# Macaron attention kernel: set-up moved under the manual schedule, shorter lag between the two score passes, and a separate ending for the last batch

A Trainium2 kernel in Tile, reviewed for correctness before it was run.

## The reference

~~~python
import numpy as np
import jax
import jax.numpy as jnp
def _softmax(x, axis=-1):
    return jax.nn.softmax(x, axis=axis)
def _gelu(x):
    return jax.nn.gelu(x, approximate=True)
def _silu(x):
    return jax.nn.silu(x)
def _sigmoid(x):
    return jax.nn.sigmoid(x)
def _layernorm(x, axis=-1, eps=1e-05):
    m = jnp.mean(x, axis=axis, keepdims=True)
    v = jnp.var(x, axis=axis, keepdims=True)
    return (x - m) / jnp.sqrt(v + eps)
def _scatter_add(tgt, idx, src, axis=0):
    return tgt.at[idx].add(src)
def _segment_sum(src, seg, n):
    return jax.ops.segment_sum(src, seg, n)
kernel_name = 'mk_macaron_d1_jaxref_r8_867f2d'
def setup_inputs(seed: int=0):
    np.random.seed(seed)
    _w = jnp.asarray
    def _L0_attn_setup():
        import jax, jax.numpy as jnp
        import numpy as np
        B, L, D = (2, 256, 128)
        H, HD = (16, 64)
        LD = 32
        key = jax.random.key(seed)
        ks = jax.random.split(key, 6)
        s = lambda fan_in: 1.0 / np.sqrt(fan_in)
        x_bld = jax.random.normal(ks[0], (B, L, D), dtype=jnp.float32)
        Wq = jax.random.normal(ks[1], (D, H, HD), dtype=jnp.float32) * s(D)
        Wkv_down = jax.random.normal(ks[2], (D, LD), dtype=jnp.float32) * s(D)
        Wk_up = jax.random.normal(ks[3], (LD, H, HD), dtype=jnp.float32) * s(LD)
        Wv_up = jax.random.normal(ks[4], (LD, H, HD), dtype=jnp.float32) * s(LD)
        Wout = jax.random.normal(ks[5], (H, HD, D), dtype=jnp.float32) * s(H * HD)
        return {'x_bld': x_bld, 'Wq': Wq, 'Wkv_down': Wkv_down, 'Wk_up': Wk_up, 'Wv_up': Wv_up, 'Wout': Wout}
    _L0_attn_in = _L0_attn_setup()
    def _L0_ffn_setup():
        import jax, jax.numpy as jnp
        import numpy as np
        INT4_QMAX = 7.0
        def simulate_quantize_int4(w):
            scale = jnp.max(jnp.abs(w)) / INT4_QMAX
            q = jnp.clip(jnp.round(w / scale), -8.0, 7.0)
            return q * scale
        key = jax.random.key(seed)
        k_x, k_w, k_bias, k_a, k_b = jax.random.split(key, 5)
        d_in, features, rank = (128, 128, 16)
        x = jax.random.normal(k_x, (4, 1024, d_in), dtype=jnp.float32)
        kernel = jax.random.normal(k_w, (d_in, features), dtype=jnp.float32)
        bias = jax.random.normal(k_bias, (features,), dtype=jnp.float32)
        a = jax.random.normal(k_a, (d_in, rank), dtype=jnp.float32) * (1.0 / np.sqrt(d_in))
        b = jax.random.normal(k_b, (rank, features), dtype=jnp.float32) * 0.01
        return {'x': x, 'kernel': kernel, 'bias': bias, 'a': a, 'b': b}
    _L0_ffn_in = _L0_ffn_setup()
    _d = {'L0_attn_x_bld': _L0_attn_in['x_bld'], 'L0_attn_Wq': _L0_attn_in['Wq'], 'L0_attn_Wkv_down': _L0_attn_in['Wkv_down'], 'L0_attn_Wk_up': _L0_attn_in['Wk_up'], 'L0_attn_Wv_up': _L0_attn_in['Wv_up'], 'L0_attn_Wout': _L0_attn_in['Wout'], 'L0_ffn_kernel': _L0_ffn_in['kernel'], 'L0_ffn_bias': _L0_ffn_in['bias'], 'L0_ffn_a': _L0_ffn_in['a'], 'L0_ffn_b': _L0_ffn_in['b']}
    _x0 = _d['L0_attn_x_bld']
    _d['L0_attn_x_bld'] = jax.random.normal(jax.random.fold_in(jax.random.key(seed), 1), (16, 512, 128), dtype=_x0.dtype)
    del _x0
    return _d
def reference(L0_attn_x_bld, L0_attn_Wq, L0_attn_Wkv_down, L0_attn_Wk_up, L0_attn_Wv_up, L0_attn_Wout, L0_ffn_kernel, L0_ffn_bias, L0_ffn_a, L0_ffn_b):
    def _L0_attn_ref(x_bld, Wq, Wkv_down, Wk_up, Wv_up, Wout):
        import jax, jax.numpy as jnp
        import numpy as np
        B, L, D = (2, 256, 128)
        H, HD = (16, 64)
        LD = 32
        q_blhd = jnp.einsum('bld,dhk->blhk', x_bld, Wq)
        latent_bll = jnp.einsum('bld,dc->blc', x_bld, Wkv_down)
        k_blhd = jnp.einsum('blc,chk->blhk', latent_bll, Wk_up)
        v_blhd = jnp.einsum('blc,chk->blhk', latent_bll, Wv_up)
        attn = jnp.einsum('bqhd,bkhd->bhqk', q_blhd, k_blhd) / jnp.sqrt(jnp.asarray(HD, dtype=x_bld.dtype))
        l = x_bld.shape[1]
        mask = (jnp.arange(l)[None, :] <= jnp.arange(l)[:, None])[None, None]
        neg_inf = jnp.finfo(attn.dtype).min
        attn = jax.nn.softmax(jnp.where(mask, attn, neg_inf), axis=-1)
        y_blhd = jnp.einsum('bhqk,bkhd->bqhd', attn, v_blhd)
        return jnp.einsum('bqhd,hdo->bqo', y_blhd, Wout)
    def _L0_ffn_ref(x, kernel, bias, a, b):
        import jax, jax.numpy as jnp
        import numpy as np
        INT4_QMAX = 7.0
        def simulate_quantize_int4(w):
            scale = jnp.max(jnp.abs(w)) / INT4_QMAX
            q = jnp.clip(jnp.round(w / scale), -8.0, 7.0)
            return q * scale
        w = simulate_quantize_int4(kernel)
        y = jnp.einsum('bsd,df->bsf', x, w) + bias
        lora = jnp.einsum('bsr,rf->bsf', jnp.einsum('bsd,dr->bsr', x, a), b)
        return y + lora
    x = L0_attn_x_bld
    x = x + 0.5 * _L0_ffn_ref(_layernorm(x, axis=-1), L0_ffn_kernel, L0_ffn_bias, L0_ffn_a, L0_ffn_b)
    x = x + _L0_attn_ref(_layernorm(x, axis=-1), L0_attn_Wq, L0_attn_Wkv_down, L0_attn_Wk_up, L0_attn_Wv_up, L0_attn_Wout)
    x = x + 0.5 * _L0_ffn_ref(_layernorm(x, axis=-1), L0_ffn_kernel, L0_ffn_bias, L0_ffn_a, L0_ffn_b)
    return x
_drawn_inputs = setup_inputs
def setup_inputs(seed=0):
    import zlib
    import numpy as np
    out = dict(_drawn_inputs(seed))
    spreads = {}
    factors = {'L0_ffn_a': 8.0, 'L0_ffn_b': 8.0}
    for name, (base, spread) in spreads.items():
        noise = np.random.default_rng([zlib.crc32(name.encode()), seed]).standard_normal(out[name].shape)
        drawn = base * np.exp(spread * noise) if base else spread * noise
        out[name] = jnp.asarray(drawn.astype(out[name].dtype))
    for name, factor in factors.items():
        out[name] = (out[name] * factor).astype(out[name].dtype)
    return out
~~~

## The kernel before

This version passed the check below.

~~~python
from contextlib import ExitStack
import concourse.bass as bass
import concourse.tile as tile
from concourse import bass_isa, mybir
from concourse.bass import ts
from concourse.masks import make_causal_mask, make_identity
from concourse._compat import with_exitstack
F32 = mybir.dt.float32
BF16 = mybir.dt.bfloat16
AF = mybir.ActivationFunctionType
ALU = mybir.AluOpType
AX = mybir.AxisListType
PSUM = bass.MemoryType.PSUM
P = 128
EPS = 1e-5
MASK = -1e30
ROUND = 12582912.0
@with_exitstack
def macaron_kernel(
    ctx: ExitStack,
    tc: tile.TileContext,
    x: bass.AP,
    wq_t: bass.AP,
    wkv: bass.AP,
    wk_t: bass.AP,
    wv_t: bass.AP,
    wout: bass.AP,
    ffn_w: bass.AP,
    ffn_bias: bass.AP,
    ffn_a_t: bass.AP,
    ffn_b: bass.AP,
    out: bass.AP,
):
    nc = tc.nc
    B, L, D = x.shape
    LD = wkv.shape[1]
    R = ffn_b.shape[0]
    HD = 64
    H = wq_t.shape[0] // HD
    NT = L // P
    NW = H * HD // P
    HG = P // LD
    NG = H // HG
    assert D == P and NT * P == L and L <= 512 and HG == 4 and H % HG == 0
    scale = HD**-0.5
    assert scale == 0.125
    const = ctx.enter_context(tc.tile_pool(name="const", bufs=1))
    small = ctx.enter_context(tc.tile_pool(name="small", bufs=6))
    io = ctx.enter_context(tc.tile_pool(name="io", bufs=3))
    act2 = ctx.enter_context(tc.tile_pool(name="act2", bufs=2))
    probs = ctx.enter_context(tc.tile_pool(name="probs", bufs=5))
    dram = ctx.enter_context(tc.tile_pool(name="dram", bufs=4, space=bass.MemoryType.DRAM))
    ps_x = ctx.enter_context(tc.tile_pool(name="ps_x", bufs=1, space=PSUM))
    ps_o = ctx.enter_context(tc.tile_pool(name="ps_o", bufs=1, space=PSUM))
    ps_m = ctx.enter_context(tc.tile_pool(name="ps_m", bufs=3, space=PSUM))
    nc.scalar.preload_act_table_set("natural_log_exp_and_others")
    def load_x(b):
        x_sb = io.tile([P, NT, D], F32, tag="x", name=f"x_{b}")
        nc.sync.dma_start(x_sb, x[b].rearrange("(t p) d -> p t d", p=P))
        return x_sb
    xs = {0: load_x(0)}
    w_sb = const.tile([P, D], F32, tag="w_sb", name="w_sb")
    nc.scalar.dma_start(w_sb, ffn_w)
    a_sb = const.tile([R, D], F32, tag="a_sb", name="a_sb")
    nc.scalar.dma_start(a_sb, ffn_a_t)
    b_sb = const.tile([R, D], F32, tag="b_sb", name="b_sb")
    nc.scalar.dma_start(b_sb, ffn_b)
    bias_sb = const.tile([P, D], F32, tag="bias_sb", name="bias_sb")
    nc.scalar.dma_start(bias_sb, ffn_bias.partition_broadcast(P))
    wkv_sb = const.tile([P, LD], F32, tag="wkv_sb", name="wkv_sb")
    nc.scalar.dma_start(wkv_sb, wkv)
    def load_heads(src, n, name):
        t = const.tile([P, NW, n], F32, tag=name, name=name)
        nc.sync.dma_start(t, src.rearrange("(t p) n -> p t n", p=P))
        return t
    wq_sb = load_heads(wq_t, D, "wq_sb")
    wk_sb = load_heads(wk_t, LD, "wk_sb")
    wv_sb = load_heads(wv_t, LD, "wv_sb")
    wo_sb = load_heads(wout, D, "wo_sb")
    ident = const.tile([P, P], F32, tag="ident", name="ident")
    make_identity(nc, ident)
    ident_b = const.tile([P, P], BF16, tag="ident_b", name="ident_b")
    nc.vector.tensor_copy(ident_b, ident)
    mask_w = const.tile([P, NT, P], BF16, tag="mask_w", name="mask_w")
    nc.gpsimd.memset(mask_w, 0.0)
    for h in range(HG):
        rows = slice(h * LD, (h + 1) * LD)
        nc.gpsimd.affine_select(
            mask_w[rows, :, :], mask_w[rows, :, :], pattern=[[-LD, NT], [1, P]],
            compare_op=ALU.is_ge, fill=MASK, base=0, channel_multiplier=-1,
        )
    eye_b = const.tile([P, LD], BF16, tag="eye_b", name="eye_b")
    for h in range(HG):
        rows = slice(h * LD, (h + 1) * LD)
        nc.vector.tensor_copy(eye_b[rows, :], ident[rows, ts(h, LD)])
    eye2_b = const.tile([P, 2, LD], BF16, tag="eye2_b", name="eye2_b")
    for k in range(2):
        nc.vector.tensor_copy(eye2_b[:, k, :], eye_b)
    ones_b = const.tile([P, P], BF16, tag="ones_b", name="ones_b")
    nc.vector.memset(ones_b, 1.0)
    ones_f = const.tile([P, LD], F32, tag="ones_f", name="ones_f")
    nc.vector.memset(ones_f, 1.0)
    terms = []
    for k in range(2):
        t3 = const.tile([P, NT, P], BF16, tag=f"terms{k}", name=f"terms{k}")
        nc.vector.memset(t3, 0.0)
        terms.append(t3)
    seven = const.tile([P, 1], F32, tag="seven", name="seven")
    nc.vector.memset(seven, 7.0)
    def split(v, n, name):
        c = const.tile([P, n], F32, tag=f"{name}_c", name=f"{name}_c")
        hi = const.tile([P, n], F32, tag=f"{name}_hi", name=f"{name}_hi")
        lo = const.tile([P, n], F32, tag=f"{name}_lo", name=f"{name}_lo")
        nc.vector.tensor_scalar(c, v, 4097.0, None, ALU.mult)
        nc.vector.tensor_tensor(hi, c, v, ALU.subtract)
        nc.vector.tensor_tensor(hi, c, hi, ALU.subtract)
        nc.vector.tensor_tensor(lo, v, hi, ALU.subtract)
        return hi, lo
    def divide(num, den, n, name):
        rden = const.tile([P, 1], F32, tag=f"{name}_r", name=f"{name}_r")
        nc.vector.reciprocal(rden, den)
        nden = const.tile([P, 1], F32, tag=f"{name}_n", name=f"{name}_n")
        nc.vector.tensor_scalar(nden, den, -1.0, None, ALU.mult)
        q = const.tile([P, n], F32, tag=f"{name}_q", name=f"{name}_q")
        nc.vector.tensor_scalar(q, num, rden, None, ALU.mult)
        q_hi, q_lo = split(q, n, f"{name}_sq")
        d_hi, d_lo = split(nden, 1, f"{name}_sd")
        rest = const.tile([P, n], F32, tag=f"{name}_e", name=f"{name}_e")
        nc.vector.scalar_tensor_tensor(rest, q_hi, d_hi, num, ALU.mult, ALU.add)
        nc.vector.scalar_tensor_tensor(rest, q_hi, d_lo, rest, ALU.mult, ALU.add)
        nc.vector.scalar_tensor_tensor(rest, q_lo, d_hi, rest, ALU.mult, ALU.add)
        nc.vector.scalar_tensor_tensor(rest, q_lo, d_lo, rest, ALU.mult, ALU.add)
        nc.vector.scalar_tensor_tensor(q, rest, rden, q, ALU.mult, ALU.add)
        return q
    wmax = const.tile([P, 1], F32, tag="wmax", name="wmax")
    nc.vector.tensor_reduce(wmax, w_sb, AX.X, ALU.max, apply_absolute_value=True)
    wmax_all = const.tile([P, 1], F32, tag="wmax_all", name="wmax_all")
    nc.gpsimd.partition_all_reduce(wmax_all, wmax, P, bass_isa.ReduceOp.max)
    qscale = divide(wmax_all, seven, 1, "qs")
    quant = divide(w_sb, qscale, D, "qw")
    nc.vector.tensor_scalar(quant, quant, ROUND, -ROUND, ALU.add, ALU.add)
    nc.vector.tensor_scalar(quant, quant, 7.0, -8.0, ALU.min, ALU.max)
    ab = ps_m.tile([P, 512], F32, tag="m", name="ab")
    nc.tensor.matmul(ab[:, :D], lhsT=a_sb, rhs=b_sb, start=True, stop=True)
    w_eff = const.tile([P, D], F32, tag="w_eff", name="w_eff")
    nc.vector.tensor_scalar(quant, quant, qscale, None, ALU.mult)
    nc.vector.tensor_tensor(w_eff, ab[:, :D], quant, ALU.add)
    nc.vector.tensor_scalar(w_eff, w_eff, 0.5, None, ALU.mult)
    nc.vector.tensor_scalar(bias_sb, bias_sb, 0.5, None, ALU.mult)
    wqk = const.tile([P, NW, 2, LD], F32, tag="wqk", name="wqk")
    acc = ps_x.tile([P, 2, 512], F32, tag="sx", name="wqk_ps")
    for t in range(NW):
        for r in range(2):
            rows = slice(r * HD, (r + 1) * HD)
            nc.tensor.matmul(
                acc[:, r, ts(t, LD)], lhsT=wq_sb[rows, t, :], rhs=wk_sb[rows, t, :],
                start=True, stop=True,
            )
    for r in range(2):
        nc.vector.tensor_scalar(
            wqk[:, :, r, :],
            acc[:, r, : NW * LD].rearrange("p (t c) -> p t c", c=LD),
            scale, None, ALU.mult,
        )
    wqk_flat = wqk.rearrange("p t r c -> p (t r c)")
    wvo = const.tile([P, NG, D], F32, tag="wvo", name="wvo")
    acc = ps_x.tile([P, 2, 512], F32, tag="tx", name="wvo_ps")
    for g in range(NG):
        for j in range(HG):
            t, r = divmod(g * HG + j, 2)
            rows = slice(r * HD, (r + 1) * HD)
            nc.tensor.matmul(
                acc[ts(j, LD), r, ts(g, D)], lhsT=wv_sb[rows, t, :], rhs=wo_sb[rows, t, :],
                start=True, stop=True,
            )
    for j in range(HG):
        nc.vector.tensor_copy(
            wvo[ts(j, LD), :, :],
            acc[ts(j, LD), j % 2, : NG * D].rearrange("p (g d) -> p g d", d=D),
        )
    wkv4 = const.tile([P, HG, LD], F32, tag="wkv4", name="wkv4")
    for j in range(HG):
        nc.vector.tensor_copy(wkv4[:, j, :], wkv_sb)
    wkv4_flat = wkv4.rearrange("p j c -> p (j c)")
    bias_bc = bias_sb.unsqueeze(1).to_broadcast([P, NT, D])
    def ln_stats(src, name, st, blocks):
        if "stats" not in st:
            st["stats"] = small.tile([P, NT, nc.vector.BN_STATS_DIM], F32, tag="stats", name=f"st_{name}")
            st["mv"] = small.tile([P, NT, 2], F32, tag="mv", name=f"mv_{name}")
        for t in blocks:
            nc.vector.bn_stats(st["stats"][:, t, :], src[:, t, :])
        for t in blocks:
            nc.vector.bn_aggr(st["mv"][:, t, :], st["stats"][:, t, :])
        if blocks[-1] == NT - 1:
            st["v"] = small.tile([P, NT], F32, tag="v", name=f"v_{name}")
            nc.gpsimd.tensor_scalar(st["v"], st["mv"][:, :, 1], EPS, 1.0, ALU.add, ALU.mult)
    def ln_rstd(name, st):
        v = st["v"]
        y = st["y"] = small.tile([P, NT], F32, tag="y", name=f"y_{name}")
        nc.scalar.activation(y, v, AF.Ln)
        nc.scalar.activation(y, y, AF.Exp, scale=-0.5)
        e = small.tile([P, NT], F32, tag="e", name=f"e_{name}")
        nc.gpsimd.tensor_tensor(e, y, y, ALU.mult)
        nc.gpsimd.tensor_tensor(e, e, v, ALU.mult)
        nc.gpsimd.tensor_scalar(e, e, -0.5, 1.5, ALU.mult, ALU.add)
        nc.gpsimd.tensor_tensor(y, y, e, ALU.mult)
    def ln_apply(src, name, st):
        xn = st["xn"] = act2.tile([P, NT, D], F32, tag="xn", name=f"xn_{name}")
        for t in range(NT):
            nc.vector.tensor_scalar(
                xn[:, t, :], src[:, t, :], st["mv"][:, t, 0:1], st["y"][:, t : t + 1],
                ALU.subtract, ALU.mult,
            )
    def ln_turn(name, st, tag):
        tp = ps_m.tile([P, 512], F32, tag="m", name=f"tp_{name}")
        for t in range(NT):
            nc.tensor.transpose(tp[:, ts(t, P)], st["xn"][:, t, :], ident)
        xnt = st["t"] = act2.tile([P, L], F32, tag=tag, name=f"{tag}_{name}")
        nc.scalar.copy(xnt, tp[:, :L])
    def ffn(xnt, src, name, tag, bufs):
        xb = act2.tile([P, NT, D], F32, tag="xb", name=f"xb_{name}")
        nc.gpsimd.tensor_tensor(xb, src, bias_bc, ALU.add)
        fp = ps_m.tile([P, NT, D], F32, tag="m", name=f"fp_{name}")
        for t in range(NT):
            nc.tensor.matmul(fp[:, t, :], lhsT=xnt[:, ts(t, P)], rhs=w_eff, start=True, stop=True)
        dst = io.tile([P, NT, D], F32, tag=tag, name=f"{tag}_{name}", bufs=bufs)
        nc.vector.tensor_tensor(dst, fp, xb, ALU.add)
        return dst
    def front(b, st):
        x_sb = xs.pop(b)
        if b + 1 < B:
            xs[b + 1] = load_x(b + 1)
        na, nb = f"a{b}", f"b{b}"
        a, c = {}, {}
        ln_stats(x_sb, na, a, (0, 1))
        yield
        ln_stats(x_sb, na, a, (2, 3))
        yield
        ln_rstd(na, a)
        yield
        ln_apply(x_sb, na, a)
        yield
        ln_turn(na, a, "xnt")
        yield
        yield
        x1 = st["x1"] = ffn(a["t"], x_sb, na, "x1", 6)
        yield
        ln_stats(x1, nb, c, (0, 1))
        yield
        ln_stats(x1, nb, c, (2, 3))
        yield
        ln_rstd(nb, c)
        yield
        ln_apply(x1, nb, c)
        yield
        yield
        ln_turn(nb, c, "xnt_b")
        xnt = c["t"]
        yield
        yield
        mp = ps_m.tile([P, 512], F32, tag="m", name=f"kt_ps_{b}")
        nc.tensor.matmul(mp[:, :L], lhsT=wkv4_flat, rhs=xnt, start=True, stop=True)
        kt = st["kt"] = act2.tile([P, L], F32, tag="kt", name=f"kt_{b}", bufs=3)
        nc.vector.tensor_copy(kt, mp[:, :L])
        yield
        yield
        mp = ps_m.tile([P, NT, LD], F32, tag="m", name=f"lat_ps_{b}")
        for t in range(NT):
            nc.tensor.matmul(mp[:, t, :], lhsT=xnt[:, ts(t, P)], rhs=wkv_sb, start=True, stop=True)
        lat = st["lat"] = act2.tile([P, NT, LD], F32, tag="lat", name=f"lat_{b}", bufs=3)
        nc.vector.tensor_copy(lat, mp)
        yield
        yield
        qt = st["qt"] = act2.tile([P, NG, L], F32, tag="qt", name=f"qt_{b}", bufs=3)
        for g in range(NG):
            mp = ps_m.tile([P, 512], F32, tag="m", name=f"qt_ps_{b}_{g}")
            nc.tensor.matmul(mp[:, :L], lhsT=wqk_flat[:, ts(g, P)], rhs=xnt, start=True, stop=True)
            nc.scalar.copy(qt[:, g, :], mp[:, :L])
            yield
            yield
    def tail(b, st):
        yp = ps_m.tile([P, NT, D], F32, tag="m", name=f"yp_{b}")
        for t in range(NT):
            for g in range(NG):
                nc.tensor.matmul(
                    yp[:, t, :], lhsT=st["ot"][:, g, ts(t, P)], rhs=wvo[:, g, :],
                    start=(g == 0), stop=(g == NG - 1),
                )
            if t < NT - 1:
                yield
                yield
                if t == 0:
                    yield
                    yield
        x2 = io.tile([P, NT, D], F32, tag="x2", name=f"x2_{b}")
        nc.vector.tensor_tensor(x2, yp, st["x1"], ALU.add)
        yield
        c, nm = {}, f"c{b}"
        ln_stats(x2, nm, c, (0, 1))
        yield
        ln_stats(x2, nm, c, (2, 3))
        yield
        ln_rstd(nm, c)
        yield
        ln_apply(x2, nm, c)
        yield
        yield
        yield
        yield
        ln_turn(nm, c, "xnt_c")
        yield
        yield
        yield
        yield
        x3 = ffn(c["t"], x2, nm, "x3", 3)
        nc.sync.dma_start(out[b].rearrange("(t p) d -> p t d", p=P), x3)
        yield
    S_CHUNKS = (((1, 0), (0, 256)), ((3, 0),), ((2, 0),))
    T_CHUNKS = (((0, 0, 256, 0), (1, 128, 128, 256)), ((0, 256, 256, 0), (1, 256, 256, 256)),
                ((2, 256, 256, 0), (3, 384, 128, 256)))
    T_COLS = (384, 512, 384)
    def s_parts(sc, st, g, c, pair):
        small_, large = [], []
        for s in range(NT):
            for k in range(2):
                h = 2 * pair + k
                rows = ts(h, LD)
                if c == 0:
                    dst = sc[:, k, 128:384].rearrange("p (u n) -> p u n", u=2)[:, :, ts(s, LD)]
                    eye = eye2_b[rows, :, :]
                else:
                    d = S_CHUNKS[c][0][0] * P
                    dst = sc[:, k, d + s * LD : d + (s + 1) * LD]
                    eye = eye_b[rows, :]
                small_.append((dst, mask_w[rows, s, :], eye, s == 0, False))
        for i, col in S_CHUNKS[c]:
            for k0 in range(0, (i + 1) * P, 256):
                n = min(256, (i + 1) * P - k0)
                for k in range(2):
                    rows = ts(2 * pair + k, LD)
                    large.append((sc[:, k, col + k0 : col + k0 + n], st["qt"][rows, g, ts(i, P)],
                                  st["kt"][rows, k0 : k0 + n], False, True))
        return small_, large
    def t_parts(sc, st, g, c, pair):
        small_, large = [], []
        for n_, (j, q0, n, col) in enumerate(T_CHUNKS[c]):
            for k in range(2):
                h = 2 * pair + k
                small_.append((sc[:, k, col : col + n], ones_b[h * LD : h * LD + 3, :],
                               st["rows", g][h * LD : h * LD + 3, q0 : q0 + n], n_ == 0, False))
            for k in range(2):
                rows = ts(2 * pair + k, LD)
                large.append((sc[:, k, col : col + n], st["kt"][rows, ts(j, P)],
                              st["qt"][rows, g, q0 : q0 + n], False, True))
        return small_, large
    def burst(s_unit, t_unit):
        lists = []
        if t_unit:
            st, g, c, pair = t_unit
            tx = ps_x.tile([P, 2, 512], F32, tag="tx", name=f"tx_{st['b']}_{g}_{c}_{pair}")
            lists.append(t_parts(tx, *t_unit))
        if s_unit:
            st, g, c, pair = s_unit
            sx = ps_x.tile([P, 2, 512], F32, tag="sx", name=f"sx_{st['b']}_{g}_{c}_{pair}")
            lists.append(s_parts(sx, *s_unit))
        for kind in range(2):
            seqs = [x[kind] for x in lists]
            for i in range(0, max(map(len, seqs), default=0), 2):
                for seq in seqs:
                    for dst, w, mv, first, last in seq[i : i + 2]:
                        nc.tensor.matmul(dst, lhsT=w, rhs=mv, start=first, stop=last, skip_group_check=True)
        if s_unit:
            st, g, c, pair = s_unit
            if ("nmax", g) not in st:
                st["nmax", g] = small.tile([P, NT, HG], F32, tag="nmax", name=f"nmax_{st['b']}_{g}")
            for i, col in S_CHUNKS[c]:
                nc.vector.tensor_reduce(
                    st["nmax", g][:, i, ts(pair, 2)], sx[:, :, col : col + (i + 1) * P], AX.X, ALU.max,
                    negate=True,
                )
        if t_unit:
            st, g, c, pair = t_unit
            if pair == 0:
                st["pt", g, c] = probs.tile([P, HG, 512], F32, tag="pt", name=f"pt_{st['b']}_{g}_{c}")
            pt = st["pt", g, c][:, ts(pair, 2), :]
            n = T_COLS[c]
            nc.scalar.activation(pt[:, :, :n], tx[:, :, :n], AF.Exp)
            if c != 1:
                diag = pt.rearrange("p h (u n) -> p h u n", u=2)[:, :, :, :P]
                nc.gpsimd.affine_select(
                    diag, diag, pattern=[[0, 2], [0, 2], [1, P]], compare_op=ALU.is_ge, fill=0.0,
                    base=0, channel_multiplier=-1,
                )
    def maxima(st, g, k):
        t3 = terms[k].rearrange("p i (h c) -> p i h c", c=LD)
        left = st["nmax", g]
        for r in range(3):
            nc.gpsimd.tensor_copy(t3[:, :, :, r], left)
            if r < 2:
                rest = small.tile([P, NT, HG], F32, tag=f"rest{r}", name=f"rest{r}_{st['b']}_{g}")
                nc.gpsimd.tensor_tensor(rest, left, t3[:, :, :, r], ALU.subtract)
                left = rest
    def maxima_t(st, g, k):
        tp = ps_m.tile([P, NT, P], BF16, tag="m", name=f"mt_{st['b']}_{g}")
        for i in range(NT):
            nc.tensor.transpose(tp[:, i, :], terms[k][:, i, :], ident_b)
        rows = st["rows", g] = act2.tile([P, NT * P], BF16, tag="rows", name=f"rows_{st['b']}_{g}", bufs=3)
        nc.scalar.copy(rows, tp.rearrange("p i q -> p (i q)"))
    def values(st, g, c):
        half = 0 if c == 0 else 1
        if c < 2:
            st["o_ps"] = ps_o.tile([P, 512], F32, tag="o", name=f"o_{st['b']}_{g}_{half}")
        o_ps, pt = st["o_ps"], st["pt", g, c]
        for n_, (j, q0, n, col) in enumerate(T_CHUNKS[c]):
            q = q0 - 256 * half
            for what in range(2):
                w = ones_f if what else st["lat"][:, j, :]
                for h in range(HG):
                    nc.tensor.matmul(
                        o_ps[ts(h, LD), 256 * what + q : 256 * what + q + n], lhsT=w,
                        rhs=pt[:, h, col : col + n], start=(c < 2 and n_ == 0 and not what),
                        stop=(c != 1 and n_ == 1), skip_group_check=True,
                    )
        if c == 1:
            return
        if half == 0:
            st["osb", g] = act2.tile([P, 2, 512], F32, tag="osb", name=f"osb_{st['b']}_{g}", bufs=4)
        nc.scalar.copy(st["osb", g][:, half, :], o_ps)
        if half:
            sums = dram.tile([HG, 2, 256], F32, tag="sums", name=f"sums_{st['b']}_{g}")
            for h in range(HG):
                nc.sync.dma_start(sums[h : h + 1], st["osb", g][h * LD : h * LD + 1, :, 256:])
            st["sums", g] = small.tile([P, HG * L // P], F32, tag="sum", name=f"sum_{st['b']}_{g}")
            nc.sync.dma_start(st["sums", g], sums.rearrange("h u n -> (h u n)").rearrange("(p n) -> p n", p=P))
    def reciprocals(st, g):
        rec = small.tile([P, HG * L // P], F32, tag="rec", name=f"rec_{st['b']}_{g}")
        nc.vector.reciprocal(rec, st["sums", g])
        recs = dram.tile([HG, L], F32, tag="recs", name=f"recs_{st['b']}_{g}")
        nc.sync.dma_start(recs.rearrange("h n -> (h n)").rearrange("(p n) -> p n", p=P), rec)
        rb = st["rb", g] = act2.tile([P, L], F32, tag="rb", name=f"rb_{st['b']}_{g}", bufs=3)
        for h in range(HG):
            nc.sync.dma_start(rb[ts(h, LD), :], recs[h : h + 1, :].partition_broadcast(LD))
    def normalise(st, g):
        if g == 0:
            st["ot"] = act2.tile([P, NG, L], F32, tag="ot", name=f"ot_{st['b']}")
        nc.gpsimd.tensor_tensor(
            st["ot"][:, g, :].rearrange("p (u n) -> p u n", u=2), st["osb", g][:, :, :256],
            st["rb", g].rearrange("p (u n) -> p u n", u=2), ALU.mult,
        )
    ctx.enter_context(tc.manual_schedule())
    states = [{"b": b} for b in range(B)]
    groups = [(states[b], g) for b in range(B) for g in range(NG)]
    N = len(groups)
    STEPS = 6
    LAG = 2
    for _ in front(0, states[0]):
        pass
    def at(n):
        return groups[n] if 0 <= n < N else None
    fronts, tails = [], []
    def advance(gens):
        for x in list(gens):
            if next(x, "done") == "done":
                gens.remove(x)
    WINDOW = NG * STEPS
    for step in range((N + LAG + 2) * STEPS):
        slot, r = divmod(step, STEPS)
        s_at, t_at = at(slot), at(slot - LAG)
        c = r // 2
        pair = r % 2
        burst((*s_at, c, 1 - pair) if s_at else None, (*t_at, c, pair) if t_at else None)
        w, phase = divmod(step, WINDOW)
        if phase == WINDOW - 4 and w + 2 < B or step == 0 and B > 1:
            b = w + 2 if step else 1
            fronts.append(front(b, states[b]))
        if phase == 0 and 0 <= w - 2 < B:
            tails.append(tail(w - 2, states[w - 2]))
        m_at = at(slot - 1)
        if m_at and r == 0:
            maxima(*m_at, slot % 2)
        if m_at and r == 2:
            maxima_t(*m_at, slot % 2)
        if r == 1 and at(slot - LAG - 1):
            values(*at(slot - LAG - 1), 2)
        if r == 0 and at(slot - LAG - 2):
            reciprocals(*at(slot - LAG - 2))
        if r == 4 and at(slot - LAG - 2):
            normalise(*at(slot - LAG - 2))
        if t_at and r in (3, 5):
            values(*t_at, r // 2 - 1)
        advance(fronts)
        advance(tails)
    for x in tails:
        for _ in x:
            pass
    for b in range(w - 1, B):
        for _ in tail(b, states[b]):
            pass
def kernel(
    L0_attn_x_bld, L0_attn_Wq, L0_attn_Wkv_down, L0_attn_Wk_up, L0_attn_Wv_up, L0_attn_Wout,
    L0_ffn_kernel, L0_ffn_bias, L0_ffn_a, L0_ffn_b,
):
    import numpy as np
    import concourse.bacc as bacc
    from concourse.bass_utils import run_bass_kernel_spmd
    def heads_first(w):
        w = np.asarray(w)
        return w.reshape(w.shape[0], -1).T
    wout = np.asarray(L0_attn_Wout)
    bias = np.asarray(L0_ffn_bias)
    ins = {
        "x": L0_attn_x_bld,
        "wq_t": heads_first(L0_attn_Wq),
        "wkv": L0_attn_Wkv_down,
        "wk_t": heads_first(L0_attn_Wk_up),
        "wv_t": heads_first(L0_attn_Wv_up),
        "wout": wout.reshape(-1, wout.shape[2]),
        "ffn_w": L0_ffn_kernel,
        "ffn_bias": bias.reshape(1, -1),
        "ffn_a_t": np.asarray(L0_ffn_a).T,
        "ffn_b": L0_ffn_b,
    }
    nc = bacc.Bacc("TRN2", target_bir_lowering=False, num_devices=1)
    arrays, args = {}, []
    for name, a in ins.items():
        a = np.ascontiguousarray(a)
        arrays[f"in_{name}_dram"] = a
        args.append(
            nc.dram_tensor(f"in_{name}_dram", a.shape, mybir.dt.from_np(a.dtype), kind="ExternalInput").ap()
        )
    shape = arrays["in_x_dram"].shape
    args.append(nc.dram_tensor("out_0_dram", shape, F32, kind="ExternalOutput").ap())
    with tile.TileContext(nc) as tc:
        macaron_kernel(tc, *args)
    r = run_bass_kernel_spmd(nc, [arrays], core_ids=[0])
    return r.results[0]["out_0_dram"]
~~~

## The change

The change shortens the start and end of the kernel. Set-up is now interleaved by hand with the first batch's front, the weight maximum crosses partitions through TensorE instead of GpSimd, and filler matmuls keep the PE clock up. The transposed pass now follows the score pass by 10 steps instead of 12, and single-stream steps alternate between the two PSUM tiles. The last two head groups normalise straight from PSUM, and the last batch gets its own compact tail.

~~~diff
--- before.py
+++ after.py
@@ -52,8 +52,9 @@
     dram = ctx.enter_context(tc.tile_pool(name="dram", bufs=4, space=bass.MemoryType.DRAM))
     ps_x = ctx.enter_context(tc.tile_pool(name="ps_x", bufs=1, space=PSUM))
     ps_o = ctx.enter_context(tc.tile_pool(name="ps_o", bufs=1, space=PSUM))
     ps_m = ctx.enter_context(tc.tile_pool(name="ps_m", bufs=3, space=PSUM))
+    ctx.enter_context(tc.manual_schedule())
     nc.scalar.preload_act_table_set("natural_log_exp_and_others")
     def load_x(b):
         x_sb = io.tile([P, NT, D], F32, tag="x", name=f"x_{b}")
         nc.sync.dma_start(x_sb, x[b].rearrange("(t p) d -> p t d", p=P))
@@ -74,40 +75,44 @@
         nc.sync.dma_start(t, src.rearrange("(t p) n -> p t n", p=P))
         return t
     wq_sb = load_heads(wq_t, D, "wq_sb")
     wk_sb = load_heads(wk_t, LD, "wk_sb")
+    xs[1] = load_x(1)
     wv_sb = load_heads(wv_t, LD, "wv_sb")
     wo_sb = load_heads(wout, D, "wo_sb")
     ident = const.tile([P, P], F32, tag="ident", name="ident")
     make_identity(nc, ident)
+    ones_b = const.tile([P, P], BF16, tag="ones_b", name="ones_b")
+    nc.vector.memset(ones_b, 1.0)
+    ones_f = const.tile([P, P], F32, tag="ones_f", name="ones_f")
+    nc.vector.memset(ones_f, 1.0)
+    terms = []
+    for k in range(2):
+        t3 = const.tile([P, NT, P], BF16, tag=f"terms{k}", name=f"terms{k}")
+        nc.vector.memset(t3, 0.0)
+        terms.append(t3)
     ident_b = const.tile([P, P], BF16, tag="ident_b", name="ident_b")
     nc.vector.tensor_copy(ident_b, ident)
-    mask_w = const.tile([P, NT, P], BF16, tag="mask_w", name="mask_w")
-    nc.gpsimd.memset(mask_w, 0.0)
-    for h in range(HG):
-        rows = slice(h * LD, (h + 1) * LD)
-        nc.gpsimd.affine_select(
-            mask_w[rows, :, :], mask_w[rows, :, :], pattern=[[-LD, NT], [1, P]],
-            compare_op=ALU.is_ge, fill=MASK, base=0, channel_multiplier=-1,
-        )
     eye_b = const.tile([P, LD], BF16, tag="eye_b", name="eye_b")
     for h in range(HG):
         rows = slice(h * LD, (h + 1) * LD)
         nc.vector.tensor_copy(eye_b[rows, :], ident[rows, ts(h, LD)])
     eye2_b = const.tile([P, 2, LD], BF16, tag="eye2_b", name="eye2_b")
     for k in range(2):
         nc.vector.tensor_copy(eye2_b[:, k, :], eye_b)
-    ones_b = const.tile([P, P], BF16, tag="ones_b", name="ones_b")
-    nc.vector.memset(ones_b, 1.0)
-    ones_f = const.tile([P, LD], F32, tag="ones_f", name="ones_f")
-    nc.vector.memset(ones_f, 1.0)
-    terms = []
-    for k in range(2):
-        t3 = const.tile([P, NT, P], BF16, tag=f"terms{k}", name=f"terms{k}")
-        nc.vector.memset(t3, 0.0)
-        terms.append(t3)
-    seven = const.tile([P, 1], F32, tag="seven", name="seven")
-    nc.vector.memset(seven, 7.0)
+    mask_w = const.tile([P, NT, P], BF16, tag="mask_w", name="mask_w")
+    nc.gpsimd.memset(mask_w, 0.0)
+    def masks():
+        for h in range(HG):
+            rows = slice(h * LD, (h + 1) * LD)
+            nc.gpsimd.affine_select(
+                mask_w[rows, :, :], mask_w[rows, :, :], pattern=[[-LD, NT], [1, P]],
+                compare_op=ALU.is_ge, fill=MASK, base=0, channel_multiplier=-1,
+            )
+    idle = ps_o.tile([P, 512], F32, tag="o", name="idle")
+    def keep_clock(n):
+        for _ in range(n):
+            nc.tensor.matmul(idle[:, :P], lhsT=ident, rhs=ident, start=True, stop=True)
     def split(v, n, name):
         c = const.tile([P, n], F32, tag=f"{name}_c", name=f"{name}_c")
         hi = const.tile([P, n], F32, tag=f"{name}_hi", name=f"{name}_hi")
         lo = const.tile([P, n], F32, tag=f"{name}_lo", name=f"{name}_lo")
@@ -115,74 +120,90 @@
         nc.vector.tensor_tensor(hi, c, v, ALU.subtract)
         nc.vector.tensor_tensor(hi, c, hi, ALU.subtract)
         nc.vector.tensor_tensor(lo, v, hi, ALU.subtract)
         return hi, lo
-    def divide(num, den, n, name):
+    def divisor(den, name):
         rden = const.tile([P, 1], F32, tag=f"{name}_r", name=f"{name}_r")
         nc.vector.reciprocal(rden, den)
         nden = const.tile([P, 1], F32, tag=f"{name}_n", name=f"{name}_n")
         nc.vector.tensor_scalar(nden, den, -1.0, None, ALU.mult)
+        return (rden, *split(nden, 1, f"{name}_sd"))
+    def divide(num, den, n, name):
+        rden, d_hi, d_lo = den
         q = const.tile([P, n], F32, tag=f"{name}_q", name=f"{name}_q")
         nc.vector.tensor_scalar(q, num, rden, None, ALU.mult)
         q_hi, q_lo = split(q, n, f"{name}_sq")
-        d_hi, d_lo = split(nden, 1, f"{name}_sd")
         rest = const.tile([P, n], F32, tag=f"{name}_e", name=f"{name}_e")
         nc.vector.scalar_tensor_tensor(rest, q_hi, d_hi, num, ALU.mult, ALU.add)
         nc.vector.scalar_tensor_tensor(rest, q_hi, d_lo, rest, ALU.mult, ALU.add)
         nc.vector.scalar_tensor_tensor(rest, q_lo, d_hi, rest, ALU.mult, ALU.add)
         nc.vector.scalar_tensor_tensor(rest, q_lo, d_lo, rest, ALU.mult, ALU.add)
         nc.vector.scalar_tensor_tensor(q, rest, rden, q, ALU.mult, ALU.add)
         return q
-    wmax = const.tile([P, 1], F32, tag="wmax", name="wmax")
-    nc.vector.tensor_reduce(wmax, w_sb, AX.X, ALU.max, apply_absolute_value=True)
-    wmax_all = const.tile([P, 1], F32, tag="wmax_all", name="wmax_all")
-    nc.gpsimd.partition_all_reduce(wmax_all, wmax, P, bass_isa.ReduceOp.max)
-    qscale = divide(wmax_all, seven, 1, "qs")
-    quant = divide(w_sb, qscale, D, "qw")
-    nc.vector.tensor_scalar(quant, quant, ROUND, -ROUND, ALU.add, ALU.add)
-    nc.vector.tensor_scalar(quant, quant, 7.0, -8.0, ALU.min, ALU.max)
-    ab = ps_m.tile([P, 512], F32, tag="m", name="ab")
-    nc.tensor.matmul(ab[:, :D], lhsT=a_sb, rhs=b_sb, start=True, stop=True)
+    seven = const.tile([P, 1], F32, tag="seven", name="seven")
+    nc.vector.memset(seven, 7.0)
+    seven = divisor(seven, "qs")
     w_eff = const.tile([P, D], F32, tag="w_eff", name="w_eff")
-    nc.vector.tensor_scalar(quant, quant, qscale, None, ALU.mult)
-    nc.vector.tensor_tensor(w_eff, ab[:, :D], quant, ALU.add)
-    nc.vector.tensor_scalar(w_eff, w_eff, 0.5, None, ALU.mult)
-    nc.vector.tensor_scalar(bias_sb, bias_sb, 0.5, None, ALU.mult)
+    def largest_weight():
+        wmax = const.tile([P, 1], F32, tag="wmax", name="wmax")
+        nc.vector.tensor_reduce(wmax, w_sb, AX.X, ALU.max, apply_absolute_value=True)
+        tp = ps_m.tile([P, 512], F32, tag="m", name="wmax_t")
+        nc.tensor.transpose(tp[:1, :P], wmax, ident)
+        top = const.tile([1, 1], F32, tag="wtop", name="wtop")
+        nc.vector.tensor_reduce(top, tp[:1, :P], AX.X, ALU.max)
+        row = const.tile([1, P], F32, tag="wrow", name="wrow")
+        nc.vector.tensor_scalar(row, ones_f[:1, :], top, None, ALU.mult)
+        tp = ps_m.tile([P, 512], F32, tag="m", name="wrow_t")
+        nc.tensor.transpose(tp[:, :1], row, ident[:1, :1])
+        wmax_all = const.tile([P, 1], F32, tag="wmax_all", name="wmax_all")
+        nc.vector.tensor_copy(wmax_all, tp[:, :1])
+        return wmax_all
+    def quantised(qscale, ab):
+        quant = divide(w_sb, divisor(qscale, "qw"), D, "qw")
+        nc.vector.tensor_scalar(quant, quant, ROUND, -ROUND, ALU.add, ALU.add)
+        nc.vector.tensor_scalar(quant, quant, 7.0, -8.0, ALU.min, ALU.max)
+        nc.vector.tensor_scalar(quant, quant, qscale, None, ALU.mult)
+        nc.vector.tensor_tensor(w_eff, ab[:, :D], quant, ALU.add)
+        nc.vector.tensor_scalar(w_eff, w_eff, 0.5, None, ALU.mult)
     wqk = const.tile([P, NW, 2, LD], F32, tag="wqk", name="wqk")
-    acc = ps_x.tile([P, 2, 512], F32, tag="sx", name="wqk_ps")
-    for t in range(NW):
+    wqk_flat = wqk.rearrange("p t r c -> p (t r c)")
+    wqk_ps = ps_x.tile([P, 2, 512], F32, tag="sx", name="wqk_ps")
+    def query_weights():
+        for t in range(NW):
+            for r in range(2):
+                rows = slice(r * HD, (r + 1) * HD)
+                nc.tensor.matmul(
+                    wqk_ps[:, r, ts(t, LD)], lhsT=wq_sb[rows, t, :], rhs=wk_sb[rows, t, :],
+                    start=True, stop=True,
+                )
+    def query_weights_out():
+        for r in range(2):
+            nc.vector.tensor_scalar(
+                wqk[:, :, r, :],
+                wqk_ps[:, r, : NW * LD].rearrange("p (t c) -> p t c", c=LD),
+                scale, None, ALU.mult,
+            )
+    wvo = const.tile([P, NG, D], F32, tag="wvo", name="wvo")
+    def value_weights():
         for r in range(2):
             rows = slice(r * HD, (r + 1) * HD)
-            nc.tensor.matmul(
-                acc[:, r, ts(t, LD)], lhsT=wq_sb[rows, t, :], rhs=wk_sb[rows, t, :],
-                start=True, stop=True,
-            )
-    for r in range(2):
-        nc.vector.tensor_scalar(
-            wqk[:, :, r, :],
-            acc[:, r, : NW * LD].rearrange("p (t c) -> p t c", c=LD),
-            scale, None, ALU.mult,
-        )
-    wqk_flat = wqk.rearrange("p t r c -> p (t r c)")
-    wvo = const.tile([P, NG, D], F32, tag="wvo", name="wvo")
-    acc = ps_x.tile([P, 2, 512], F32, tag="tx", name="wvo_ps")
-    for g in range(NG):
+            acc = ps_m.tile([P, 512], F32, tag="m", name=f"wvo_ps{r}")
+            for g in range(NG):
+                for j in range(r, HG, 2):
+                    nc.tensor.matmul(
+                        acc[ts(j, LD), ts(g, D)], lhsT=wv_sb[rows, (g * HG + j) // 2, :],
+                        rhs=wo_sb[rows, (g * HG + j) // 2, :], start=True, stop=True,
+                    )
+            for j in range(r, HG, 2):
+                nc.vector.tensor_copy(
+                    wvo[ts(j, LD), :, :], acc[ts(j, LD), : NG * D].rearrange("p (g d) -> p g d", d=D)
+                )
+            yield
+    wkv4 = const.tile([P, HG, LD], F32, tag="wkv4", name="wkv4")
+    wkv4_flat = wkv4.rearrange("p j c -> p (j c)")
+    def latent_weights():
         for j in range(HG):
-            t, r = divmod(g * HG + j, 2)
-            rows = slice(r * HD, (r + 1) * HD)
-            nc.tensor.matmul(
-                acc[ts(j, LD), r, ts(g, D)], lhsT=wv_sb[rows, t, :], rhs=wo_sb[rows, t, :],
-                start=True, stop=True,
-            )
-    for j in range(HG):
-        nc.vector.tensor_copy(
-            wvo[ts(j, LD), :, :],
-            acc[ts(j, LD), j % 2, : NG * D].rearrange("p (g d) -> p g d", d=D),
-        )
-    wkv4 = const.tile([P, HG, LD], F32, tag="wkv4", name="wkv4")
-    for j in range(HG):
-        nc.vector.tensor_copy(wkv4[:, j, :], wkv_sb)
-    wkv4_flat = wkv4.rearrange("p j c -> p (j c)")
+            nc.vector.tensor_copy(wkv4[:, j, :], wkv_sb)
     bias_bc = bias_sb.unsqueeze(1).to_broadcast([P, NT, D])
     def ln_stats(src, name, st, blocks):
         if "stats" not in st:
             st["stats"] = small.tile([P, NT, nc.vector.BN_STATS_DIM], F32, tag="stats", name=f"st_{name}")
@@ -227,10 +248,10 @@
         nc.vector.tensor_tensor(dst, fp, xb, ALU.add)
         return dst
     def front(b, st):
         x_sb = xs.pop(b)
-        if b + 1 < B:
-            xs[b + 1] = load_x(b + 1)
+        if b + 2 < B:
+            xs[b + 2] = load_x(b + 2)
         na, nb = f"a{b}", f"b{b}"
         a, c = {}, {}
         ln_stats(x_sb, na, a, (0, 1))
         yield
@@ -314,9 +335,9 @@
         yield
         x3 = ffn(c["t"], x2, nm, "x3", 3)
         nc.sync.dma_start(out[b].rearrange("(t p) d -> p t d", p=P), x3)
         yield
-    S_CHUNKS = (((1, 0), (0, 256)), ((3, 0),), ((2, 0),))
+    S_CHUNKS = (((3, 0),), ((1, 0), (0, 256)), ((2, 0),))
     T_CHUNKS = (((0, 0, 256, 0), (1, 128, 128, 256)), ((0, 256, 256, 0), (1, 256, 256, 256)),
                 ((2, 256, 256, 0), (3, 384, 128, 256)))
     T_COLS = (384, 512, 384)
     def s_parts(sc, st, g, c, pair):
@@ -324,9 +345,9 @@
         for s in range(NT):
             for k in range(2):
                 h = 2 * pair + k
                 rows = ts(h, LD)
-                if c == 0:
+                if len(S_CHUNKS[c]) == 2:
                     dst = sc[:, k, 128:384].rearrange("p (u n) -> p u n", u=2)[:, :, ts(s, LD)]
                     eye = eye2_b[rows, :, :]
                 else:
                     d = S_CHUNKS[c][0][0] * P
@@ -352,17 +373,22 @@
                 rows = ts(2 * pair + k, LD)
                 large.append((sc[:, k, col : col + n], st["kt"][rows, ts(j, P)],
                               st["qt"][rows, g, q0 : q0 + n], False, True))
         return small_, large
-    def burst(s_unit, t_unit):
+    def burst(s_unit, t_unit, odd):
         lists = []
+        s_tag, t_tag = "sx", "tx"
+        if odd and not t_unit:
+            s_tag = "tx"
+        if odd and not s_unit:
+            t_tag = "sx"
         if t_unit:
             st, g, c, pair = t_unit
-            tx = ps_x.tile([P, 2, 512], F32, tag="tx", name=f"tx_{st['b']}_{g}_{c}_{pair}")
+            tx = ps_x.tile([P, 2, 512], F32, tag=t_tag, name=f"tx_{st['b']}_{g}_{c}_{pair}")
             lists.append(t_parts(tx, *t_unit))
         if s_unit:
             st, g, c, pair = s_unit
-            sx = ps_x.tile([P, 2, 512], F32, tag="sx", name=f"sx_{st['b']}_{g}_{c}_{pair}")
+            sx = ps_x.tile([P, 2, 512], F32, tag=s_tag, name=f"sx_{st['b']}_{g}_{c}_{pair}")
             lists.append(s_parts(sx, *s_unit))
         for kind in range(2):
             seqs = [x[kind] for x in lists]
             for i in range(0, max(map(len, seqs), default=0), 2):
@@ -413,16 +439,19 @@
         o_ps, pt = st["o_ps"], st["pt", g, c]
         for n_, (j, q0, n, col) in enumerate(T_CHUNKS[c]):
             q = q0 - 256 * half
             for what in range(2):
-                w = ones_f if what else st["lat"][:, j, :]
+                w = ones_f[:, :LD] if what else st["lat"][:, j, :]
                 for h in range(HG):
                     nc.tensor.matmul(
                         o_ps[ts(h, LD), 256 * what + q : 256 * what + q + n], lhsT=w,
                         rhs=pt[:, h, col : col + n], start=(c < 2 and n_ == 0 and not what),
                         stop=(c != 1 and n_ == 1), skip_group_check=True,
                     )
         if c == 1:
+            return
+        if direct(st, g):
+            outputs(st, g, half)
             return
         if half == 0:
             st["osb", g] = act2.tile([P, 2, 512], F32, tag="osb", name=f"osb_{st['b']}_{g}", bufs=4)
         nc.scalar.copy(st["osb", g][:, half, :], o_ps)
@@ -431,8 +460,18 @@
             for h in range(HG):
                 nc.sync.dma_start(sums[h : h + 1], st["osb", g][h * LD : h * LD + 1, :, 256:])
             st["sums", g] = small.tile([P, HG * L // P], F32, tag="sum", name=f"sum_{st['b']}_{g}")
             nc.sync.dma_start(st["sums", g], sums.rearrange("h u n -> (h u n)").rearrange("(p n) -> p n", p=P))
+    def direct(st, g):
+        return st["b"] == B - 1 and g >= NG - 2
+    def outputs(st, g, half):
+        rec = act2.tile([P, 256], F32, tag="late", name=f"late_{g}_{half}")
+        nc.vector.reciprocal(rec, st["o_ps"][:, 256:])
+        nc.vector.tensor_tensor(turned(st)[:, g, ts(half, 256)], st["o_ps"][:, :256], rec, ALU.mult)
+    def turned(st):
+        if "ot" not in st:
+            st["ot"] = act2.tile([P, NG, L], F32, tag="ot", name=f"ot_{st['b']}")
+        return st["ot"]
     def reciprocals(st, g):
         rec = small.tile([P, HG * L // P], F32, tag="rec", name=f"rec_{st['b']}_{g}")
         nc.vector.reciprocal(rec, st["sums", g])
         recs = dram.tile([HG, L], F32, tag="recs", name=f"recs_{st['b']}_{g}")
@@ -440,21 +479,87 @@
         rb = st["rb", g] = act2.tile([P, L], F32, tag="rb", name=f"rb_{st['b']}_{g}", bufs=3)
         for h in range(HG):
             nc.sync.dma_start(rb[ts(h, LD), :], recs[h : h + 1, :].partition_broadcast(LD))
     def normalise(st, g):
-        if g == 0:
-            st["ot"] = act2.tile([P, NG, L], F32, tag="ot", name=f"ot_{st['b']}")
         nc.gpsimd.tensor_tensor(
-            st["ot"][:, g, :].rearrange("p (u n) -> p u n", u=2), st["osb", g][:, :, :256],
+            turned(st)[:, g, :].rearrange("p (u n) -> p u n", u=2), st["osb", g][:, :, :256],
             st["rb", g].rearrange("p (u n) -> p u n", u=2), ALU.mult,
         )
-    ctx.enter_context(tc.manual_schedule())
+    def last_tail(st):
+        b = st["b"]
+        yp = ps_m.tile([P, NT, D], F32, tag="m", name=f"yp_{b}")
+        def project(g):
+            for t in range(NT):
+                nc.tensor.matmul(
+                    yp[:, t, :], lhsT=st["ot"][:, g, ts(t, P)], rhs=wvo[:, g, :],
+                    start=(g == 0 and t == 0), stop=(g == NG - 1), skip_group_check=True,
+                )
+        for g in range(NG - 1):
+            project(g)
+            yield
+        project(NG - 1)
+        x2 = io.tile([P, NT, D], F32, tag="x2", name=f"x2_{b}")
+        stats = small.tile([P, NT, nc.vector.BN_STATS_DIM], F32, tag="stats", name=f"st_c{b}")
+        mv = small.tile([P, NT, 2], F32, tag="mv", name=f"mv_c{b}")
+        nc.vector.tensor_tensor(x2, yp, st["x1"], ALU.add)
+        for t in range(NT):
+            nc.vector.bn_stats(stats[:, t, :], x2[:, t, :])
+        for t in range(NT):
+            nc.vector.bn_aggr(mv[:, t, :], stats[:, t, :])
+        v, y, e = (small.tile([P, NT], F32, tag=k, name=f"{k}_c{b}") for k in "vye")
+        nc.vector.tensor_scalar(v, mv[:, :, 1], EPS, 1.0, ALU.add, ALU.mult)
+        nc.scalar.activation(y, v, AF.Ln)
+        nc.scalar.activation(y, y, AF.Exp, scale=-0.5)
+        nc.vector.tensor_tensor(e, y, y, ALU.mult)
+        nc.vector.tensor_tensor(e, e, v, ALU.mult)
+        nc.vector.tensor_scalar(e, e, -0.5, 1.5, ALU.mult, ALU.add)
+        nc.vector.tensor_tensor(y, y, e, ALU.mult)
+        xn = act2.tile([P, NT, D], F32, tag="xn", name=f"xn_c{b}")
+        xnt = act2.tile([P, NT, P], F32, tag="xnt_c", name=f"xnt_c_c{b}")
+        tps = [ps_m.tile([P, 2, P], F32, tag="m", name=f"tp_c{b}_{u}") for u in range(2)]
+        fp = ps_o.tile([P, NT, D], F32, tag="o", name=f"fp_c{b}")
+        x3 = io.tile([P, NT, D], F32, tag="x3", name=f"x3_c{b}")
+        for t in range(NT):
+            nc.vector.tensor_scalar(xn[:, t, :], x2[:, t, :], mv[:, t, 0:1], y[:, t : t + 1], ALU.subtract, ALU.mult)
+        nc.vector.tensor_tensor(x2, x2, bias_bc, ALU.add)
+        for t in range(NT):
+            nc.tensor.transpose(tps[t // 2][:, t % 2, :], xn[:, t, :], ident)
+        for u in range(2):
+            nc.scalar.copy(xnt[:, ts(u, 2), :], tps[u])
+        for t in range(NT):
+            nc.tensor.matmul(fp[:, t, :], lhsT=xnt[:, t, :], rhs=w_eff, start=True, stop=True)
+        for u in range(2):
+            nc.vector.tensor_tensor(x3[:, ts(u, 2), :], fp[:, ts(u, 2), :], x2[:, ts(u, 2), :], ALU.add)
+            queue = nc.scalar if u else nc.sync
+            queue.dma_start(out[b].rearrange("(t p) d -> p t d", p=P)[:, ts(u, 2), :], x3[:, ts(u, 2), :])
+        yield
     states = [{"b": b} for b in range(B)]
     groups = [(states[b], g) for b in range(B) for g in range(NG)]
     N = len(groups)
     STEPS = 6
-    LAG = 2
-    for _ in front(0, states[0]):
+    LAG = 10
+    first = front(0, states[0])
+    keep_clock(14)
+    next(first)
+    next(first)
+    next(first)
+    wmax_all = largest_weight()
+    qscale = divide(wmax_all, seven, 1, "qs")
+    query_weights()
+    next(first)
+    next(first)
+    masks()
+    ab = ps_m.tile([P, 512], F32, tag="m", name="ab")
+    nc.tensor.matmul(ab[:, :D], lhsT=a_sb, rhs=b_sb, start=True, stop=True)
+    nc.vector.tensor_scalar(bias_sb, bias_sb, 0.5, None, ALU.mult)
+    quantised(qscale, ab)
+    keep_clock(10)
+    next(first)
+    query_weights_out()
+    latent_weights()
+    next(first)
+    keep_clock(14)
+    for _ in first:
         pass
     def at(n):
         return groups[n] if 0 <= n < N else None
     fronts, tails = [], []
@@ -462,40 +567,46 @@
         for x in list(gens):
             if next(x, "done") == "done":
                 gens.remove(x)
     WINDOW = NG * STEPS
-    for step in range((N + LAG + 2) * STEPS):
+    LAST = N * STEPS + LAG
+    for step in range(LAST + 2):
         slot, r = divmod(step, STEPS)
-        s_at, t_at = at(slot), at(slot - LAG)
-        c = r // 2
+        t_slot, t_r = divmod(step - LAG, STEPS)
+        s_at, t_at = at(slot), at(t_slot)
         pair = r % 2
-        burst((*s_at, c, 1 - pair) if s_at else None, (*t_at, c, pair) if t_at else None)
+        if s_at or t_at:
+            burst((*s_at, r // 2, 1 - pair) if s_at else None, (*t_at, t_r // 2, pair) if t_at else None, pair)
         w, phase = divmod(step, WINDOW)
         if phase == WINDOW - 4 and w + 2 < B or step == 0 and B > 1:
             b = w + 2 if step else 1
             fronts.append(front(b, states[b]))
-        if phase == 0 and 0 <= w - 2 < B:
+        if step == 2 * STEPS:
+            fronts.append(value_weights())
+        if phase == 0 and 0 <= w - 2 < B - 1:
             tails.append(tail(w - 2, states[w - 2]))
         m_at = at(slot - 1)
         if m_at and r == 0:
             maxima(*m_at, slot % 2)
         if m_at and r == 2:
             maxima_t(*m_at, slot % 2)
-        if r == 1 and at(slot - LAG - 1):
-            values(*at(slot - LAG - 1), 2)
-        if r == 0 and at(slot - LAG - 2):
-            reciprocals(*at(slot - LAG - 2))
-        if r == 4 and at(slot - LAG - 2):
-            normalise(*at(slot - LAG - 2))
-        if t_at and r in (3, 5):
-            values(*t_at, r // 2 - 1)
+        p_at = at(t_slot - 1)
+        if t_r == 1 and p_at:
+            values(*p_at, 2)
+        if t_r == 0 and at(t_slot - 2) and not direct(*at(t_slot - 2)):
+            reciprocals(*at(t_slot - 2))
+        if t_r == 4 and at(t_slot - 2) and not direct(*at(t_slot - 2)):
+            normalise(*at(t_slot - 2))
+        if t_at and t_r in (3, 5):
+            values(*t_at, t_r // 2 - 1)
         advance(fronts)
         advance(tails)
+        if not s_at:
+            advance(tails)
+        if step == LAST - 1:
+            tails.append(last_tail(states[B - 1]))
     for x in tails:
         for _ in x:
-            pass
-    for b in range(w - 1, B):
-        for _ in tail(b, states[b]):
             pass
 def kernel(
     L0_attn_x_bld, L0_attn_Wq, L0_attn_Wkv_down, L0_attn_Wk_up, L0_attn_Wv_up, L0_attn_Wout,
     L0_ffn_kernel, L0_ffn_bias, L0_ffn_a, L0_ffn_b,
~~~

## The check

The check is the build for the chip, then a run in the instruction-level simulator with its race detector on. The run must end, and the outputs must be finite and agree with the reference within bounds. The ways it can end:

A. it passes
B. a data race: two accesses to the same memory (SBUF, PSUM or DRAM) that nothing orders, a PSUM bank conflict among them
C. a semaphore race: a wait that different increments can meet, or an increment or clear that is not ordered with a wait and can change what the wait sees
D. deadlock or hang: instructions wait on each other for ever, whether the build finds the cycle, the simulator stops, or the run times out
E. NaN or inf turns up in an output or on the way
F. wrong values: finite, but they differ from the reference by more than the check allows
G. a read of memory that was never written or still holds another tile's data, or an access out of bounds
H. the build refuses the kernel: no space, an operand or instruction that the hardware rules do not allow, or a check of the builder such as low-precision accumulation
I. the chip stops the program with an error

## The review, before the run

**Order under `manual_schedule`.** Set-up is now in program order, so every producer must be emitted before its consumer.
- `quantised` and the bias halving precede front segment 6, which holds `ffn`.
- `query_weights_out` and `latent_weights` precede the `kt` and `qt` segments.
- `masks()` precedes the first burst.
- `value_weights` runs at steps 12 and 13; `wvo` is first read by `tail(0)` at step 48.

**PSUM space.** `sx` and `tx` take 2 banks each, `o` takes 1 and `m` takes 3, which is 8 of 8.

Every `m` tile except `ab` and `yp` is written and read inside one segment. `ab` has no other `m` tile before its read. `yp` overlaps at most one other at a time. In `last_tail`, `yp` is read into `x2` before the two `tps` tiles are first written. `fp` takes the `o` slot after the last `outputs`. `idle` is only written by PE, and its last use precedes the first `values`. No slot waits on an accessor emitted later.

**Lag.** With `LAG = 10`, t_r = (r+2) mod 6, so its parity matches `pair`. For slot n:
- scores run at steps 6n to 6n+5, `maxima` at 6n+6 and `maxima_t` at 6n+8;
- the transposed pass runs at 6n+10 to 6n+15;
- `values` runs at 6n+13, 6n+15 and 6n+17;
- `reciprocals` runs at 6n+22 and `normalise` at 6n+26.

`rows` (3 buffers), `osb` (4), `rb` (3) and `pt` (5) all outlive their last reader. `ot` for batch b is filled by step 24b+44, and `tail(b)` starts at 24b+48.

**x loads.** Three buffers hold x_b, x_{b+1} and x_{b+2}. `load_x(b + 2)` needs the slot of x_{b-1}, whose last reader is segment 6 of the previous front, already emitted.

**Ending.** This deserves the least trust.
- N·STEPS = 384 and `LAST` = 394, so the loop ends at step 395.
- `tail(14)` starts at step 384 and advances twice per step, reaching `ffn` at 394. `tail(13)` read `ot_13` by step 368.
- `ot_15` is first written at step 385 by `outputs` for g=2, before `normalise` for g=0 at 386. `turned` allocates on whichever comes first.
- `outputs` runs at 385 and 389 for g=2, and at 391 and 395 for g=3. `normalise` for g=1 runs at 392.
- `last_tail` projects g=0 and 1 at step 394, then g=2 and 3 at step 395, after that step's `values`. Every slice of `ot` is written before it is read.

**Accumulation bits.** `start=(g == 0 and t == 0)` clears the whole bank on all four quadrants. The other t columns then overwrite at g=0 and add afterwards, matching the zero region in the Trainium skill's "PSUM — Partial Sum Buffer". `value_weights` uses only single-shot matmuls. Each `acc` holds one row half, so different row tiles do not share a bank.

**Reordered `S_CHUNKS`.** The `len(S_CHUNKS[c]) == 2` test keeps `eye2_b` with the pair (1, 0). For i=3, the mask columns 384–511 and the two 256-column matmuls fit the bank.

**Alternating tags.** `sx` and `tx` have equal shapes, and each is drained by DVE or ACT before reuse.

**Weight maximum.** `[128,1]` with a 128×128 identity gives `[1,128]`; `[1,128]` with `ident[:1, :1]` gives `[128,1]`. Both are fp32 and should be exact. `ones_f` is now `[P, P]`, and `values` slices `[:, :LD]`. `divisor` and `divide` keep distinct tags and the same arithmetic.

**Direct normalisation.** The ones matmul repeats each sum over its 32 partitions. All 256 sum columns are written and positive, and each DVE op has one PSUM input.

**Last tail numerics.** Bias is added to `x2` after `xn` has read it, on the same engine. `bias_sb` and `w_eff` already carry the 0.5. The two output DMAs cover disjoint halves.

**SBUF.** About 193 KiB per partition against roughly 208 usable, by the Trainium skill's "SBUF — State Buffer".

Residual doubt lies in builder rules for the one-column transposes and in set-up helpers under the manual schedule.

A 86%, B 3%, C 1%, D 4%, E 1%, F 2%, G 1%, H 2%, I 0%.

Forecast: A

## The result

The version passed the check. It also gave the right result on a Trainium2 chip.

## An earlier try

An earlier version of this change deadlocked:

~~~text
DeadlockException: Deadlock detected!
Tile fp_c15_18044 (needed by I-18057, InstMatmult from kernel.py::530) is waiting for a slot of tag 'o' of pool 'ps_o' (bufs=1); all of that tag's slots are held by o_15_3_1_17974.
If the tiles on a line above must be live at the same time, raise bufs= for their tag or give some of them another tag.
  line 645, in kernel: with tile.TileContext(nc) as tc:
~~~

From that version to this one:

~~~diff
--- before.py
+++ after.py
@@ -184,20 +184,19 @@
             )
     wvo = const.tile([P, NG, D], F32, tag="wvo", name="wvo")
     def value_weights():
-        acc = [ps_m.tile([P, 512], F32, tag="m", name=f"wvo_ps{r}") for r in range(2)]
-        for g in range(NG):
-            for j in range(HG):
-                t, r = divmod(g * HG + j, 2)
-                rows = slice(r * HD, (r + 1) * HD)
-                nc.tensor.matmul(
-                    acc[r][ts(j, LD), ts(g, D)], lhsT=wv_sb[rows, t, :], rhs=wo_sb[rows, t, :],
-                    start=True, stop=True,
+        for r in range(2):
+            rows = slice(r * HD, (r + 1) * HD)
+            acc = ps_m.tile([P, 512], F32, tag="m", name=f"wvo_ps{r}")
+            for g in range(NG):
+                for j in range(r, HG, 2):
+                    nc.tensor.matmul(
+                        acc[ts(j, LD), ts(g, D)], lhsT=wv_sb[rows, (g * HG + j) // 2, :],
+                        rhs=wo_sb[rows, (g * HG + j) // 2, :], start=True, stop=True,
+                    )
+            for j in range(r, HG, 2):
+                nc.vector.tensor_copy(
+                    wvo[ts(j, LD), :, :], acc[ts(j, LD), : NG * D].rearrange("p (g d) -> p g d", d=D)
                 )
-        for j in range(HG):
-            nc.vector.tensor_copy(
-                wvo[ts(j, LD), :, :],
-                acc[j % 2][ts(j, LD), : NG * D].rearrange("p (g d) -> p g d", d=D),
-            )
             yield
     wkv4 = const.tile([P, HG, LD], F32, tag="wkv4", name="wkv4")
     wkv4_flat = wkv4.rearrange("p j c -> p (j c)")
@@ -603,7 +602,7 @@
         advance(tails)
         if not s_at:
             advance(tails)
-        if step == LAST - 2:
+        if step == LAST - 1:
             tails.append(last_tail(states[B - 1]))
     for x in tails:
         for _ in x:
~~~

## Why

**The ending is the place an earlier try decides.**
- N·STEPS is 384 and LAST is 394, and `range(LAST + 2)` ends at step 395.
- The second `o` tile of batch 15, group 3 is first written at step 393, where t_r is 5 and `values(*t_at, t_r // 2 - 1)` runs with c = 1.
- Its remaining accesses come at step 395, where t_r is 1: `values(*p_at, 2)` emits the matmuls for c = 2, and `outputs` then reads the bank.

In the earlier try, `if step == LAST - 2` appended `last_tail` at the end of step 392. Past step 384 there is no score unit, so `advance(tails)` runs twice a step. Groups 0 and 1 were projected at step 393, and groups 2, 3 and everything after them were emitted at step 394.

Code order was therefore:
- first write of `o_15_3_1` (step 393);
- first matmul into `fp_c15` (step 394);
- last matmuls into and reads of `o_15_3_1` (step 395).

`ps_o` has one buffer, so the matmul into `fp` waited for the release of `o_15_3_1`. That release needed accesses that follow the waiting matmul on the same PE stream, in the order `manual_schedule` keeps. The message names this waiter, this holder and tag `o`.

With `LAST - 1`, groups 0 and 1 are projected at step 394. Groups 2, 3 and the rest come at step 395, after that step's `values`, so every access of `o_15_3_1` precedes `fp`.

The same slip held a second fault. `project(NG - 1)` at step 394 would have read the upper half of `ot[:, 3, :]`, which `outputs` writes only at step 395. The build stopped first, so this was not run.

**Accumulation in `last_tail`.** Here g is the outer loop, so four column groups of one bank are open together. `start=(g == 0 and t == 0)` clears the bank's bits once, and each later t at g = 0 overwrites clear columns. With `start=(g == 0)`, as in `tail` where t is outer, each new t would clear the bits of the earlier columns. The g = 1 matmuls would then replace those sums instead of adding: finite wrong values (not run).

**Writers of `ot` for batch 15.** `outputs` writes at steps 385, 389, 391 and 395, and `normalise` at 386 and 392. `turned` allocates on whichever comes first. Leaving the allocation in `normalise` under `g == 0` would have left `st["ot"]` missing at step 385 (not run).

**The `o` slot in set-up.** `idle` is written by `keep_clock` only during set-up, and the first `values` comes at step 13. A `keep_clock` call after that would have put `idle` in the position `o_15_3_1` held (not run).

**Swapped tags.** A lone score unit takes `tx` on odd steps, up to step 9. The first transposed unit takes `tx` at step 10, after the step 9 tile's `tensor_reduce` is emitted.

**What the evidence does not settle.** Two places differ between the try and this version. The message concerns tag `o`, while `value_weights` uses tag `m`. No simulator run shows whether holding both of its accumulators at once would also have failed.

## On a chip

A simulator pass leaves timing open, but the version also gave the right result on a Trainium2 chip. Nothing shown says whether the filler matmuls in `keep_clock` gain time; the Trainium skill's "TensorE: Matmul & The Clock Gate" says that sustained PE activity releases the clock gate.

## The review in hindsight

The review was right. The step that decided it was the count of the ending: "`last_tail` projects g=0 and 1 at step 394, then g=2 and 3 at step 395, after that step's `values`". Together with "`fp` takes the `o` slot after the last `outputs`", it closes the place where the earlier try deadlocked by one step. It also named the ending as the part to trust least.

One count needs its base stated. The review puts `ffn` in "front segment 6", which holds when segments are counted from zero. After `ln_turn(na, a, "xnt")` the generator yields twice, so counted from one segment 6 is empty and `ffn` is in segment 7. The conclusion stands either way, since `quantised` and the bias halving come before both, and the x slots are still read before `load_x` refills them.

The doubt it kept over the one-column transposes and the set-up helpers did not come true.

## What to carry to other kernels

When a hand-scheduled kernel gains a special ending that borrows a single-buffer tag, write down the step of the current holder's last access and of the borrower's first write, counting every generator advance. Here one step too early put the waiter ahead of the work that frees its slot, and the build reported a deadlock. When the loops of an accumulation are swapped so that several column groups of one bank are open at once, check that in each 32-partition quadrant of the bank the start flag is on the first matmul issued there and on no other while those groups are open.
